# A change to a kernel

A Trainium2 kernel in Tile for eight cores. Each change is traced through the code before it is run; then its result is given, and at the end why.

## The inputs

From the reference program:

~~~python
kernel_name = 'mk_perceiver_d1_seqx_r2_40a6de'
~~~

The reference program's inputs, by name, type and shape, before any split over the cores:

~~~text
x: bfloat16 [4, 128, 512]
ctx_1024: bfloat16 [4, 2048, 512]
L0_xattn_Wq: bfloat16 [512, 512]
L0_xattn_bq: bfloat16 [512]
L0_xattn_Wk: bfloat16 [512, 512]
L0_xattn_bk: bfloat16 [512]
L0_xattn_Wv: bfloat16 [512, 512]
L0_xattn_bv: bfloat16 [512]
L0_xattn_Wo: bfloat16 [512, 512]
L0_xattn_bo: bfloat16 [512]
L0_attn_Wq: bfloat16 [512, 512]
L0_attn_Wk: bfloat16 [512, 512]
L0_attn_Wv: bfloat16 [512, 512]
L0_attn_Eq: bfloat16 [129, 32]
L0_attn_Ek: bfloat16 [129, 32]
L0_attn_Ev: bfloat16 [129, 32]
L0_ffn_Wq: bfloat16 [512, 512]
L0_ffn_bq: bfloat16 [512]
L0_ffn_Wk: bfloat16 [512, 512]
L0_ffn_bk: bfloat16 [512]
L0_ffn_Wv: bfloat16 [512, 512]
L0_ffn_bv: bfloat16 [512]
L0_ffn_Wp: bfloat16 [512, 512]
L0_ffn_bp: bfloat16 [512]
L0_ffn_Wr: bfloat16 [15, 512]
L0_ffn_br: bfloat16 [15]
L0_ffn_Ws: bfloat16 [2, 512]
L0_ffn_bs: bfloat16 [2]
L0_ffn_temperature: bfloat16 [16, 1, 1]
L0_ffn_query_embedding: bfloat16 [16, 1, 32]
~~~

## The kernel

This version passes the check below. Parts that the changes do not touch are left out, as marked.

~~~python
import math
import concourse.bass as bass
import concourse.tile as tile
from concourse import mybir
from concourse.libnrt import PhysicalAddress, get_dma_mask_from_physical, logical_to_physical_core_id
from concourse.kernels.custom_comms.operand import DstId, remote_transfer
from concourse.kernels.custom_comms.mesh import (
    tile_mesh_allgather_device,
    tile_mesh_alltoall_device,
)
BF = mybir.dt.bfloat16
F32 = mybir.dt.float32
ALU = mybir.AluOpType
ACT = mybir.ActivationFunctionType
AX = mybir.AxisListType
GROUPS = [list(range(8))]
BAD_BELOW = 16383.5
SC = 1.0 / math.sqrt(32.0)
# ... lines 19 to 43 left out
def kernel(tc, ins, outs):
    nc = tc.nc
    PE, DVE, SA, PO, SP = nc.tensor, nc.vector, nc.scalar, nc.gpsimd, nc.sync
# ... lines 47 to 51 left out
    def alltoall(cc, sem, dst, src):
        for arm in tc.SwitchCoreId([mybir.EngineType.Pool], n=512):
            me, pas, masks, _ = routes(arm)
            cc.remote_dma_fused([
                remote_transfer(dst_ids=[DstId(rid=pas[r].rid, pnc=pas[r].pnc)], dma_engine_mask=masks[r],
                                remote_sem=sem.sem, src=src(r), dst=dst[:, me])
                for r in range(8)])
        cc.wait_inc(sem, 16, acquire=[dst[:]])
    with tc.sbuf_pool(name="const", bufs=1) as cp, \
            tc.sbuf_pool(name="dbl", bufs=2) as dp, \
            tc.manual_schedule(engines={mybir.EngineType.PE, mybir.EngineType.DVE, mybir.EngineType.Activation}):
        s1_cm = tc.sbuf_pool(name="s1", bufs=1)
        s1 = s1_cm.__enter__()
        class Late:
            after = None
            def dma_start(self, **kw):
                d = nc.sync.dma_start(**kw)
                tc.add_manual_dep(d.ins, self.after, mybir.DependencyInfo(mybir.DependencyClass.Sync,
                                                                          mybir.DependencyReason.SCHED_ONLY))
                return d
        LT = Late()
        def load_w(name, cols=512, eng=SP):
            t = cp.tile([128, 4, cols], BF, name=name + "_sb")
            eng.dma_start(out=t[:], in_=ins[name].rearrange("(c p) n -> p c n", p=128))
            return t
        def load_bc(name, n, parts=128, eng=SP):
            t = cp.tile([parts, n], BF, name=name + "_bc")
            eng.dma_start(out=t[:], in_=ins[name].rearrange("(o n) -> o n", o=1).to_broadcast([parts, n]))
            return t
        def load_pp(name, eng=SP):
            t = cp.tile([128, 4], BF, name=name + "_pp")
            with nc.allow_non_contiguous_dma(reason="bias"):
                eng.dma_start(out=t[:], in_=ins[name].rearrange("(c p) -> p c", p=128))
            tf = cp.tile([128, 4], F32, name=name + "_ppf")
            PO.tensor_copy(out=tf[:], in_=t[:])
            return tf
# ... lines 88 to 93 stand in the diff
        PO.memset(ident[:], 1.0)
        PO.affine_select(out=ident[:], in_=ident[:], compare_op=ALU.is_equal, fill=0.0, base=0,
                         pattern=[[-1, 128]], channel_multiplier=1)
        selk = cp.tile([128, 256], BF, name="selk")
        selk1 = cp.tile([1, 256], BF, name="selk1")
        selq = cp.tile([128, 256], BF, name="selq")
        selq1 = cp.tile([1, 256], BF, name="selq1")
        PO.memset(selk[:], 1.0)
        PO.affine_select(out=selk[:], in_=selk[:], compare_op=ALU.is_equal, fill=0.0, base=-191,
                         pattern=[[1, 256]], channel_multiplier=1)
        PO.memset(selk[0:1, 191:256], 1.0)
        PO.memset(selk1[:], 0.0)
        PO.memset(selk1[:, 0:64], 1.0)
        PO.memset(selq[:], 1.0)
        PO.affine_select(out=selq[:], in_=selq[:], compare_op=ALU.is_equal, fill=0.0, base=63,
                         pattern=[[-1, 256]], channel_multiplier=1)
# ... lines 110 to 115 stand in the diff
        wq_x = load_w("L0_xattn_Wq")
        bq_x = load_pp("L0_xattn_bq", SA)
        bk_x = load_pp("L0_xattn_bk", SA)
        wk_x = load_w("L0_xattn_Wk")
        SP.dma_start(out=ctx_sb[:, 4:8, :], in_=cview[:, 1])
        ev_d = nc.dram_tensor("ev_ext", [256, 32], BF)
        evt = cp.tile([128, 128, 32], BF, name="evt")
        nc.scalar.preload_act_table_set("natural_log_exp_and_others")
        ones1 = cp.tile([1, 128], BF, name="ones1")
        PO.memset(ones1[:], 1.0)
        zer = cp.tile([128, 512], BF, name="zer")
        DVE.memset(zer[:], 0.0)
        def layernorm(dst, src, n, eng=DVE):
            st = dp.tile([128, 6], F32, name="ln_st")
            mv = dp.tile([128, 2], F32, name="ln_mv")
            rs = dp.tile([128, 1], F32, name="ln_rs")
            DVE.bn_stats(out=st[:n], in_=src)
            DVE.bn_aggr(out=mv[:n], in_=st[:n])
            SA.activation(out=rs[:n], in_=mv[:n, 1:2], func=ACT.Ln, bias=epst[:n])
# ... lines 135 to 141 stand in the diff
            if evn[0] % 2:
                SA.copy(out=out, in_=in_)
            else:
                DVE.tensor_copy(out=out, in_=in_)
        with tc.psum_pool(name="ps1", bufs=3) as pp, tc.psum_pool(name="ps1s", bufs=2) as sp_, \
                tc.psum_pool(name="ps1d", bufs=1) as dpp:
            wm = pp.tile([128, 512], F32, name="pa")
            for j in range(8):
                PE.matmul(wm[:], lhsT=zer[:, 0:128], rhs=zer[:], start=True, stop=True)
            ctxT = s1.tile([128, 4, 8, 128], BF, name="ctxT")
            def ctx_transpose(t):
                pt = pp.tile([128, 4, 128], BF, name="pa")
                for c in range(4):
                    PE.transpose(out=pt[:, c, :], in_=ctx_sb[:, t, c * 128:(c + 1) * 128], identity=ident[:])
                (SA.copy if t in (1, 5, 7) else DVE.tensor_copy)(out=ctxT[:, :, t, :], in_=pt[:])
            xn = s1.tile([128, 512], BF, name="xn")
            layernorm(xn[:], xb_sb[:], 128)
            for t in range(2):
                ctx_transpose(t)
            xnT = s1.tile([128, 4, 128], BF, name="xnT")
            pt = pp.tile([128, 4, 128], BF, name="pa")
            for c in range(4):
                PE.transpose(out=pt[:, c, :], in_=xn[:, c * 128:(c + 1) * 128], identity=ident[:])
            DVE.tensor_copy(out=xnT[:], in_=pt[:])
            for t in range(2, 4):
                ctx_transpose(t)
            ps = pp.tile([128, 4, 64], F32, name="pa")
            for m in range(4):
                for c in range(4):
                    PE.matmul(ps[:, m, :], lhsT=wq_x[:, c, m * 128:(m + 1) * 128],
                              rhs=xnT[:, c, bass.ds(half * 64, 64)],
                              start=(m == 0 and c == 0), stop=c == 3, skip_group_check=True)
            qT = s1.tile([128, 4, 64], BF, name="qT")
            qdone = DVE.tensor_add(out=qT[:], in0=ps[:], in1=bq_x[:].unsqueeze(2).to_broadcast([128, 4, 64]))
            qall = cp.tile([128, 8, 256], BF, name="qall")
            tile_mesh_allgather_device(tc, qall[:], qT[:].rearrange("p m q -> p (m q)"), "R p f -> S p R f",
                                       replica_groups=GROUPS)
# ... lines 179 to 181 left out
            ek = cp.tile([128, 32], BF, name="ek")
            eq = cp.tile([128, 32], BF, name="eq")
            ek1 = cp.tile([1, 32], BF, name="ek1")
            eq1 = cp.tile([1, 32], BF, name="eq1")
            LT.dma_start(out=ek[:], in_=ins["L0_attn_Ek"][0:128, :])
            LT.dma_start(out=eq[:], in_=ins["L0_attn_Eq"][0:128, :])
            LT.dma_start(out=ek1[:], in_=ins["L0_attn_Ek"][128:129, :])
            LT.dma_start(out=eq1[:], in_=ins["L0_attn_Eq"][128:129, :])
# ... lines 190 to 193 left out
            wo_x = load_w("L0_xattn_Wo", eng=LT)
            bo_x = load_bc("L0_xattn_bo", 512, eng=LT)
            wq_a = load_w("L0_attn_Wq", 256, LT)
            wk_a = load_w("L0_attn_Wk", 256, LT)
            wv_a = load_w("L0_attn_Wv", 256, LT)
            wf = {n: load_w("L0_ffn_W" + n, eng=LT) for n in "qkvp"}
            bq_f = load_bc("L0_ffn_bq", 512, 64, LT)
            bk_fb = cp.tile([128, 4], BF, name="bk_fb")
            with nc.allow_non_contiguous_dma(reason="bias"):
                LT.dma_start(out=bk_fb[:], in_=ins["L0_ffn_bk"].rearrange("(c p) -> p c", p=128))
# ... lines 204 to 206 left out
            LT.dma_start(out=brs[:, 0:15], in_=ins["L0_ffn_br"].rearrange("(o n) -> o n", o=1).to_broadcast([64, 15]))
            LT.dma_start(out=brs[:, 15:17], in_=ins["L0_ffn_bs"].rearrange("(o n) -> o n", o=1).to_broadcast([64, 2]))
# ... lines 209 to 211 left out
            temp = cp.tile([64, 16], BF, name="temp")
            LT.dma_start(out=temp[:], in_=ins["L0_ffn_temperature"].rearrange("h a b -> (a b) h").to_broadcast([64, 16]))
            qe = cp.tile([64, 512], BF, name="qe")
            LT.dma_start(out=qe[:], in_=ins["L0_ffn_query_embedding"].rearrange("h a d -> a (h d)").to_broadcast([64, 512]))
            kT = s1.tile([128, 4, 8, 128], BF, name="kT")
            def kproj(kc, m):
                ps = pp.tile([128, 512], F32, name="pa")
                for c in range(4):
                    PE.matmul(ps[:], lhsT=wk_x[:, c, m * 128:(m + 1) * 128],
                              rhs=ctxT[:, c, kc * 4:(kc + 1) * 4, :], start=c == 0, stop=c == 3)
                dst = kT[:, m, kc * 4:(kc + 1) * 4, :].rearrange("p b k -> p (b k)")
                if m % 2 and (kc or m == 1):
                    SA.activation(out=dst, in_=ps[:], func=ACT.Identity, bias=bk_x[:, m:m + 1], scale=1.0)
                else:
                    DVE.tensor_scalar(out=dst, in0=ps[:], scalar1=bk_x[:, m:m + 1], scalar2=None, op0=ALU.add)
            v = s1.tile([128, 8, 512], BF, name="v")
            def vproj(t):
                ps = pp.tile([128, 512], F32, name="pa")
                for c in range(4):
                    PE.matmul(ps[:], lhsT=ctxT[:, c, t, :], rhs=wv_x[:, c, :], start=c == 0, stop=c == 3)
                DVE.tensor_add(out=v[:, t, :], in0=ps[:], in1=bv_x[:])
# ... lines 233 to 237 left out
            def scores(i):
                u, t = divmod(i, 4)
                qh, kc = divmod(u, 2)
# ... lines 241 to 244 left out
                SA.activation(out=e, in_=s[:].rearrange("p i m b q -> p (i m b q)"), func=ACT.Exp, scale=SC)
                if u < 3:
                    eh = dp.tile([128, 512], BF, name="eh%d" % (i % 2))
                    PO.tensor_add(out=eh[:], in0=e[:, 0:512], in1=e[:, 512:1024])
# ... lines 249 to 254 left out
            def density(i):
                u, t = divmod(i, 4)
                n = 4 if u < 3 else 16
                if t == 0:
                    dens[u] = dpp.tile([128, 64], F32, name="den_ps") if u < 3 else pp.tile([128, 64], F32, name="pa")
                for j in range(n):
                    PE.matmul(dens[u][:], lhsT=ident[:], rhs=et[i][:, j * 64:(j + 1) * 64],
# ... lines 262 to 265 left out
            PO.memset(onesc[:], 1.0)
            okf = [cp.tile([128, 2, 64], F32, name="okf%d" % k) for k in range(2)]
            def score_mm(s, u, t):
                qh, kc = divmod(u, 2)
                mp, ip = divmod(t, 2)
                for mm in range(2):
                    m = mp * 2 + mm
                    for b in range(4):
                        for j in range(2):
                            r = 32 * (ip * 2 + j)
                            PE.matmul(s[:, j, mm, b, :], lhsT=kT[r:r + 32, m, kc * 4 + b, :],
                                      rhs=qall[r:r + 32, b * 2 + qh, m * 64:(m + 1) * 64],
                                      start=(mm == 0 and b == 0), stop=True, skip_group_check=True)
            def flags(u):
                qh, kc = divmod(u, 2)
                f = okf[qh][:, kc, :]
                DVE.tensor_scalar(out=f, in0=dens[u][:], scalar1=1e-25, scalar2=None, op0=ALU.is_ge)
                DVE.scalar_tensor_tensor(out=f, in0=dens[u][:], scalar=1e30, in1=f, op0=ALU.is_le, op1=ALU.mult)
            def verdict(qh):
                fc = pp.tile([1, 128], F32, name="pa")
                PE.matmul(fc[:], lhsT=onesc[:], rhs=okf[qh][:].rearrange("p k q -> p (k q)"), start=True, stop=True)
                cnt = cp.tile([1, 1], F32, name="cnt%d" % qh)
                bad = cp.tile([1, 1], mybir.dt.int32, name="bad%d" % qh)
                DVE.tensor_reduce(out=cnt[:], in_=fc[:], axis=AX.X, op=ALU.add)
                DVE.tensor_scalar(out=bad[:], in0=cnt[:], scalar1=BAD_BELOW, scalar2=None, op0=ALU.is_lt)
                return bad
            def guard(qh, bad):
                reg = nc.values_load(bad[0:1, 0:1], min_val=0, max_val=1)
                with tc.If(reg != 0, preferred_fallthrough_block=False):
                    safe(qh)
# ... lines 296 to 300 left out
            def safe(qh):
# ... lines 302 to 304 left out
                of = osb[qh][:].rearrange("p b g q -> p (b g q)")
# ... lines 306 to 309 left out
                def four(n):
                    kc, m, b = n // 16, (n // 4) % 4, n % 4
                    for i in range(4):
                        r = slice(32 * i, 32 * i + 32)
                        DVE.tensor_copy(out=qm[r, i, :], in_=qf[r, bass.ds(b * 512 + m * 64 + qh * 256, 64)])
# ... lines 315 to 317 left out
                s = pp.tile([128, 4, 64], F32, name="pa")
# ... lines 319 to 321 left out
                with tc.For_i(0, 32) as n:
                    mx = mf[:, bass.ds((n // 16) * 64, 64)]
                    four(n)
                    DVE.tensor_reduce(out=red[:], in_=s[:].rearrange("p i q -> p q i"), axis=AX.X, op=ALU.max)
                    DVE.tensor_max(out=mx, in0=mx, in1=red[:])
                with tc.For_i(0, 32) as n:
# ... lines 328 to 331 left out
                    DVE.tensor_sub(out=sf[:], in0=s[:], in1=mx.unsqueeze(1).to_broadcast([128, 4, 64]))
                    SA.activation(out=sf[:], in_=sf[:], func=ACT.Exp, scale=SC)
                    DVE.tensor_copy(out=heads(off + qh * 8192), in_=sf[:])
                    DVE.tensor_reduce(out=red[:], in_=sf[:].rearrange("p i q -> p q i"), axis=AX.X, op=ALU.add)
                    DVE.tensor_add(out=dn, in0=dn, in1=red[:])
                DVE.reciprocal(out=dsm[:], in_=dsm[:])
                for kc in range(2):
                    e = Eall[:, (qh * 2 + kc) * 4096:(qh * 2 + kc + 1) * 4096].rearrange("p (n q) -> p n q", q=64)
                    DVE.tensor_mul(out=e, in0=e, in1=dsm[:, kc:kc + 1, :].to_broadcast([128, 64, 64]))
                with tc.For_i(0, 16) as n:
                    m, b = n // 4, n % 4
                    po = s
                    for kc in range(2):
                        PE.matmul(po[:], lhsT=vf[:, bass.ds(b * 512 + m * 128 + kc * 2048, 128)],
                                  rhs=heads((m // 2) * 2048 + (m % 2) * 256 + b * 64 + (qh * 2 + kc) * 4096),
                                  start=kc == 0, stop=kc == 1)
                    for i in range(4):
                        r = slice(32 * i, 32 * i + 32)
                        SA.copy(out=of[r, bass.ds(b * 256 + m * 64, 64)], in_=po[r, i, :])
            def norm(u):
                flags(u)
                rb = dp.tile([128, 1, 64], BF, name="rb%d" % (u % 2))
                with nc.allow_low_precision(reason="attention weights are bf16"):
                    DVE.reciprocal(out=rb[:, 0, :], in_=dens[u][:])
                for t in range(4):
                    muls.append((E[u][:, t].rearrange("p i m b q -> p (i m b) q"), rb))
            muls = []
            def mul(n):
                for _ in range(n):
                    e, rb = muls.pop(0)
                    DVE.tensor_mul(out=e, in0=e, in1=rb[:].to_broadcast([128, 16, 64]))
            pos = {}
            def pv(qh, mp, kcs):
                if kcs[0] == 0:
                    pos[mp] = pp.tile([128, 2, 4, 64], F32, name="pa")
                po = pos[mp]
                for kc in kcs:
                    for b in range(4):
                        for mm in range(2):
                            for i in range(4):
                                h = (mp * 2 + mm) * 4 + i
                                PE.matmul(po[32 * i:32 * i + 32, mm, b, :],
                                          lhsT=v[:, kc * 4 + b, h * 32:h * 32 + 32],
                                          rhs=E[qh * 2 + kc][:, mp * 2 + i // 2, i % 2, mm, b, :],
                                          start=(kc == 0 and b == 0 and mm == 0), stop=True, skip_group_check=True)
                if kcs[-1] == 0:
                    return
                dst = osb[qh][:, :, mp * 2:mp * 2 + 2, :].rearrange("p b m q -> p m b q")
# ... lines 380 to 392 stand in the diff
                pt = pp.tile([128, 4, 32], BF, name="pa")
# ... lines 394 to 412 stand in the diff
                              skip_group_check=True)
                    PE.matmul(pv_[:, j, :], lhsT=selk1[:, j * 128:(j + 1) * 128], rhs=ev1[:], start=False, stop=True,
# ... lines 415 to 429 stand in the diff
                    fill[3 + t] = [lambda t=t: vproj(2 * t), lambda t=t: vproj(2 * t + 1)]
                fill[7] = [lambda: pv(0, 0, (0, 1)), lambda: pv(0, 1, (0, 1))]
                reg = {}
                for p in range(8):
                    scores(2 * p)
                    scores(2 * p + 1)
                    if p == 6:
                        reg[0] = verdict(0)
                    if p == 7:
                        mul(3)
                        density(12)
                        density(13)
                        mul(1)
                    if p < 7 and p > 0:
                        quarter(2 * p - 2)
                        quarter(2 * p - 1)
                    for j, f in enumerate(fill[p]):
                        if p >= 3 and p < 7 and j == 0:
                            mul(1)
                        f()
                        if p < 7 and p > 0 and j == 0:
                            density(2 * p - 2)
                            density(2 * p - 1)
                    if p >= 3 and p < 7:
                        mul(1)
                density(14)
                density(15)
                mul(4)
                guard(0, reg[0])
                alltoall(cc, cc.sems[0], orx[0], lambda r: osb[0][:, r // 2].rearrange("p g q -> p (g q)"))
                pv(1, 0, (0,))
                pv(1, 1, (0,))
                reg[1] = verdict(1)
# ... lines 463 to 596 stand in the diff
        DVE.tensor_add(out=x2[:], in0=aall[:, bass.ds(bidx * 2, 2), :].rearrange("p r f -> p (r f)"), in1=x1[:])
        x2b = wp.tile([128, 512], BF, name="x2b")
        PO.tensor_copy(out=x2b[:], in_=x2[:])
        fin = wp.tile([64, 512], BF, name="fin")
        with tc.psum_pool(name="ps3", bufs=1) as pp:
            x2n = wp.tile([128, 512], BF, name="x2n")
            layernorm(x2n[:], x2[:], 128)
            x2T = wp.tile([128, 4, 128], BF, name="x2T")
            pt = pp.tile([128, 4, 128], BF, name="p_a")
            for c in range(4):
                PE.transpose(out=pt[:, c, :], in_=x2n[:, c * 128:(c + 1) * 128], identity=ident[:])
            SA.copy(out=x2T[:], in_=pt[:])
            qp = pp.tile([64, 512], F32, name="p_b")
            off = half * 64
            for c in range(4):
                PE.matmul(qp[:], lhsT=x2T[:, c, bass.ds(off, 64)], rhs=wfT["q"][:, c, :], start=c == 0, stop=c == 3)
            q3 = wp.tile([64, 16, 32], F32, name="q3")
            DVE.tensor_add(out=q3[:].rearrange("p h d -> p (h d)"), in0=qp[:], in1=bq_f[:])
            sq = wp.tile([64, 16, 32], F32, name="sq")
            DVE.tensor_mul(out=sq[:], in0=q3[:], in1=q3[:])
            nrm = wp.tile([64, 16], F32, name="nrm")
            DVE.tensor_reduce(out=nrm[:], in_=sq[:], axis=AX.X, op=ALU.add)
            SA.activation(out=nrm[:], in_=nrm[:], func=ACT.Ln)
            SA.activation(out=nrm[:], in_=nrm[:], func=ACT.Exp, scale=-0.5)
            DVE.tensor_mul(out=nrm[:], in0=nrm[:], in1=csc[:])
            DVE.tensor_mul(out=q3[:], in0=q3[:], in1=nrm[:].unsqueeze(2).to_broadcast([64, 16, 32]))
            q3b = wp.tile([64, 512], BF, name="q3b")
            DVE.tensor_add(out=q3b[:].rearrange("p (h d) -> p h d", h=16), in0=q3[:], in1=qes[:])
            kp = pp.tile([128, 4, 128], F32, name="p_c")
            for m in range(4):
                for c in range(4):
                    PE.matmul(kp[:, m, :], lhsT=wfT["k"][:, c, m * 128:(m + 1) * 128], rhs=x2T[:, c, :],
                              start=(m == 0 and c == 0), stop=c == 3, skip_group_check=True)
            k3T = wp.tile([128, 4, 128], BF, name="k3T")
            for m in range(4):
                SA.activation(out=k3T[:, m, :], in_=kp[:, m, :], func=ACT.Identity, bias=bk_f[:, m:m + 1], scale=1.0)
            vp = pp.tile([128, 512], F32, name="p_d")
            for c in range(4):
                PE.matmul(vp[:], lhsT=x2T[:, c, :], rhs=wfT["v"][:, c, :], start=c == 0, stop=c == 3)
# ... lines 636 to 638 left out
            pt = pp.tile([128, 4, 64], BF, name="p_a")
            for c in range(4):
                PE.transpose(out=pt[:, c, :], in_=q3b[:, c * 128:(c + 1) * 128], identity=ident[0:64, 0:64])
            SA.copy(out=q3T[:], in_=pt[:])
            sc3 = [pp.tile([128, 2, 128], F32, name="p_s%d" % i) for i in range(4)]
            for c in range(4):
                hh, j = c // 2, c % 2
                for i in range(4):
                    PE.matmul(sc3[i][hh * 64:hh * 64 + 64, j, :], lhsT=q3T[32 * i:32 * i + 32, c, :],
                              rhs=k3T[32 * i:32 * i + 32, c, :], start=j == 0, stop=True, skip_group_check=True)
# ... lines 649 to 651 left out
            ptp = pp.tile([128, 8, 128], BF, name="p_b")
            for i in range(4):
                DVE.tensor_reduce(out=nm3[:, i, :], in_=sc3[i][:], axis=AX.X, op=ALU.max, negate=True)
                for j in range(2):
                    SA.activation(out=P3[:, i, j, :], in_=sc3[i][:, j, :], func=ACT.Exp, bias=nm3[:, i, j:j + 1],
                                  scale=1.0, accum_out=ss3[:, i, j:j + 1])
                    PE.transpose(out=ptp[:, i * 2 + j, :], in_=P3[:, i, j, :], identity=ident[:])
            PT3 = wp.tile([128, 8, 128], BF, name="PT3")
            DVE.tensor_copy(out=PT3[:], in_=ptp[:])
            rs3 = wp.tile([128, 2, 4], F32, name="rs3")
            DVE.reciprocal(out=rs3[:], in_=ss3[:].rearrange("p i j -> p j i"))
            av = pp.tile([128, 8, 32], F32, name="p_c")
            for hh in range(2):
                for j in range(2):
                    for i in range(4):
                        h = (hh * 2 + j) * 4 + i
                        PE.matmul(av[hh * 64:hh * 64 + 64, j * 4 + i, :], lhsT=PT3[:, i * 2 + j, hh * 64:hh * 64 + 64],
                                  rhs=v3[:, h * 32:(h + 1) * 32], start=(j == 0 and i == 0), stop=True,
                                  skip_group_check=True)
            hn = wp.tile([128, 2, 128], BF, name="hn")
            DVE.tensor_mul(out=hn[:].rearrange("p j (i d) -> p (j i) d", i=4), in0=av[:],
                           in1=rs3[:].rearrange("p j i -> p (j i)").unsqueeze(2).to_broadcast([128, 8, 32]))
            pt = pp.tile([128, 2, 128], BF, name="p_a")
            for j in range(2):
                PE.transpose(out=pt[:, j, :], in_=hn[:, j, :], identity=ident[:])
            hT = wp.tile([128, 2, 128], BF, name="hT")
            DVE.tensor_copy(out=hT[:], in_=pt[:])
            gp = pp.tile([64, 17], F32, name="p_d")
# ... lines 680 to 682 left out
            op = pp.tile([64, 512], F32, name="p_b")
            for c in range(4):
                hh, j = c // 2, c % 2
                PE.matmul(op[:], lhsT=hT[:, j, hh * 64:hh * 64 + 64], rhs=wfT["p"][:, c, :], start=c == 0, stop=c == 3)
            xo = pp.tile([64, 512], F32, name="p_s0")
            PE.matmul(xo[:], lhsT=ident[:, bass.ds(off, 64)], rhs=x2b[:], start=True, stop=True)
# ... lines 689 to 695 left out
            DVE.tensor_reduce(out=gm[:, 0:1], in_=gl[:, 0:15], axis=AX.X, op=ALU.max, negate=True)
            DVE.tensor_reduce(out=gm[:, 1:2], in_=gl[:, 15:17], axis=AX.X, op=ALU.max, negate=True)
            SA.activation(out=ge[:, 0:15], in_=gl[:, 0:15], func=ACT.Exp, bias=gm[:, 0:1], accum_out=gs[:, 0:1])
            SA.activation(out=ge[:, 15:17], in_=gl[:, 15:17], func=ACT.Exp, bias=gm[:, 1:2], accum_out=gs[:, 1:2])
            gr = wp.tile([64, 2], F32, name="gr")
            DVE.reciprocal(out=gr[:], in_=gs[:])
# ... lines 702 to 704 left out
            DVE.tensor_reduce(out=t3[:], in_=t8[:, 0:3], axis=AX.X, op=ALU.add)
            sw = wp.tile([64, 2], F32, name="sw")
            DVE.tensor_scalar(out=sw[:], in0=ge[:, 15:17], scalar1=gr[:, 1:2], scalar2=None, op0=ALU.mult)
            rt = wp.tile([64, 1], F32, name="rt")
            DVE.tensor_scalar(out=rt[:], in0=t3[:], scalar1=gr[:, 0:1], scalar2=3.0, op0=ALU.mult, op1=ALU.mult)
            DVE.tensor_mul(out=rt[:], in0=rt[:], in1=sw[:, 1:2])
            g_ = wp.tile([64, 1], F32, name="g_")
            DVE.scalar_tensor_tensor(out=g_[:], in0=sw[:, 0:1], scalar=sw[:, 0:1], in1=rt[:], op0=ALU.mult, op1=ALU.add)
            DVE.tensor_scalar(out=g_[:], in0=g_[:], scalar1=2.0, scalar2=None, op0=ALU.mult)
            DVE.scalar_tensor_tensor(out=fin[:], in0=op[:], scalar=g_[:], in1=xres[:], op0=ALU.mult, op1=ALU.add)
        fall = wp.tile([64, 8, 512], BF, name="fall")
        tile_mesh_allgather_device(tc, fall[:], fin[:], "R p f -> S p R f", replica_groups=GROUPS)
        SP.dma_start(out=out_d.rearrange("b (t l) d -> l (b t) d", t=2), in_=fall[:])
        wp_cm.__exit__(None, None, None)
~~~

## The check

Each version is built for the chip and then run in the instruction-level simulator with its race detector on. The run must end, and the outputs must be finite and agree with the reference within bounds. A version can fail by a data race, a semaphore race, a deadlock, NaN or inf, wrong values, a read of memory that it has not written, or a refusal by the build. The simulator fills memory that was never written with NaN and refuses most reads of bytes that still belong to an earlier tile. Tile gives a tile its slot at its first write; tiles of one tag take their slots in the order in which the code first writes them, while other ready work may be reordered; a deadlock over slots is found when the kernel is built. The race detector takes semaphore waits and drains, with what follows from them, as order. Queue order serves between TensorE's matmuls and transposes, except in the row-tile case below; on another engine it does not order a compute instruction's write after an earlier compute instruction's read, whatever the distance. It also counts as data races, when nothing orders them, two engines on one PSUM bank and 32-partition quadrant, reads included; two matmuls from different row tiles of one tiling mode into one bank and quadrant; and two Pool instructions in which different Q7 cores both read or both write the same 16 partitions, the cores being counted from each operand's start partition. A wait on an engine's compute instruction covers its earlier compute instructions. Most reads of SBUF or PSUM bytes last written under another tensor's name are refused, padding included.

## Change 1, to the kernel above

~~~diff
--- before.py
+++ after.py
@@ -88,6 +88,11 @@
         xb_sb = cp.tile([128, 512], BF, name="xb_sb")
         ctx_sb = s1.tile([128, 8, 512], BF, name="ctx_sb")
         cview = ctx_d.rearrange("b (c k) d -> k c b d", k=128)
+        repl = cp.tile([128, 4, 4, 32], BF, name="repl")
+        qb = cp.tile([128, 32, 4, 8], BF, name="qb")
+        kb = cp.tile([128, 32, 4, 8], BF, name="kb")
+        onb = cp.tile([128, 4], BF, name="onb")
+        v2 = cp.tile([128, 8, 33], BF, name="v2")
         epst = cp.tile([128, 1], F32, name="epst")
         PO.memset(epst[:], 1e-5)
         ident = cp.tile([128, 128], BF, name="ident")
@@ -110,6 +115,13 @@
         PO.memset(selq[0:1, 0:64], 1.0)
         PO.memset(selq1[:], 0.0)
         PO.memset(selq1[:, 191:256], 1.0)
+        PO.tensor_copy(out=repl[:], in_=ident[:].rearrange("p (i d) -> p i d", i=4).unsqueeze(2).to_broadcast([128, 4, 4, 32]))
+        PO.memset(onb[:], 0.0)
+        for g in range(4):
+            PO.memset(onb[32 * g:32 * g + 32, g:g + 1], 1.0)
+        PO.memset(qb[:], 0.0)
+        PO.memset(kb[:], 0.0)
+        PO.memset(v2[:], 1.0)
         SA.dma_start(out=ctx_sb[:, 0:2, :], in_=cview[:, 0, 0:2])
         SP.dma_start(out=xb_sb[:], in_=xf_d)
         SP.dma_start(out=ctx_sb[:, 2:4, :], in_=cview[:, 0, 2:4])
@@ -135,7 +147,7 @@
             SA.activation(out=rs[:n], in_=rs[:n], func=ACT.Exp, scale=-0.5)
             DVE.tensor_scalar(out=dst, in0=src, scalar1=mv[:n, 0:1], scalar2=rs[:n], op0=ALU.subtract, op1=ALU.mult)
         osb = [cp.tile([128, 4, 4, 64], BF, name="osb%d" % k) for k in range(2)]
-        orx = [cp.tile([128, 8, 256 if k == 0 else 128], BF, name="orx%d" % k) for k in range(3)]
+        orx = [cp.tile([128, 8, 256], BF, name="orx%d" % k) for k in range(2)]
         evn = [0]
         def evac(out, in_):
             evn[0] += 1
@@ -380,13 +392,15 @@
                 SA.copy(out=dst, in_=po[:])
             wfT = {n: cp.tile([128, 4, 512], BF, name="wfT_" + n) for n in "qkvp"}
             wrsT = cp.tile([128, 4, 17], BF, name="wrsT")
-            def wprep(n, c, act=False):
-                pt = pp.tile([128, 512], BF, name="pa")
+            def wprep(n, c, act=None, pool=None):
+                pt = (pool or pp).tile([128, 512], BF, name="pa" if pool is None else "p_w")
                 for o in range(4):
                     PE.transpose(out=pt[:, o * 128:(o + 1) * 128], in_=wf[n][:, o, c * 128:(c + 1) * 128],
                                  identity=ident[:])
                 if act:
                     SA.copy(out=wfT[n][:, c, :], in_=pt[:])
+                elif act is False:
+                    DVE.tensor_copy(out=wfT[n][:, c, :], in_=pt[:])
                 else:
                     evac(wfT[n][:, c, :], pt[:])
             def wrprep():
@@ -394,19 +408,29 @@
                 for c in range(4):
                     PE.transpose(out=pt[:, c, 0:17], in_=wrs[:, c * 128:(c + 1) * 128], identity=ident[0:17, 0:17])
                 DVE.tensor_copy(out=wrsT[:], in_=pt[:, :, 0:17])
-            ekx = cp.tile([64, 256], BF, name="ekx")
-            eqx = cp.tile([32, 256], BF, name="eqx")
+            ekx = cp.tile([128, 256], BF, name="ekx")
+            eqx = cp.tile([128, 256], BF, name="eqx")
+            pex = cp.tile([128, 256], BF, name="pex")
+            post = cp.tile([128, 128], F32, name="post")
+            def table(t0, t1, sel, sel1):
+                ps = pp.tile([128, 256], F32, name="pa")
+                for g in range(4):
+                    o = ps[32 * g:32 * g + 32, 3:256]
+                    PE.matmul(o, lhsT=t0[:], rhs=sel[:, 3 - g:256 - g], start=True, stop=False, skip_group_check=True)
+                    PE.matmul(o, lhsT=t1[:], rhs=sel1[:, 3 - g:256 - g], start=False, stop=True, skip_group_check=True)
+                return ps
             def tables():
-                pe_ = pp.tile([32, 2, 256], F32, name="pa")
-                pq_ = pp.tile([32, 256], F32, name="pa")
-                PE.matmul(pe_[:, 0, :], lhsT=ek[:], rhs=selk[:], start=True, stop=False, skip_group_check=True)
-                PE.matmul(pe_[:, 0, :], lhsT=ek1[:], rhs=selk1[:], start=False, stop=True, skip_group_check=True)
-                PE.matmul(pe_[:, 1, :], lhsT=eq[:], rhs=selk[:], start=False, stop=False, skip_group_check=True)
-                PE.matmul(pe_[:, 1, :], lhsT=eq1[:], rhs=selk1[:], start=False, stop=True, skip_group_check=True)
-                PE.matmul(pq_[:], lhsT=eq[:], rhs=selq[:], start=True, stop=False)
-                PE.matmul(pq_[:], lhsT=eq1[:], rhs=selq1[:], start=False, stop=True)
-                DVE.tensor_copy(out=ekx[0:32, :], in_=pe_[:, 0, :])
-                DVE.tensor_copy(out=eqx[:], in_=pq_[:])
+                ps = table(ek, ek1, selk, selk1)
+                DVE.tensor_copy(out=ekx[:, 3:256], in_=ps[:, 3:256])
+                ps = table(eq, eq1, selk, selk1)
+                DVE.tensor_mul(out=pex[:, 3:256], in0=ps[:, 3:256], in1=ekx[:, 3:256])
+                ps = table(eq, eq1, selq, selq1)
+                SA.copy(out=eqx[:, 3:256], in_=ps[:, 3:256])
+                pp_ = pp.tile([128, 128], F32, name="pa")
+                for n in range(32):
+                    PE.matmul(pp_[:, 4 * n:4 * n + 4], lhsT=pex[:, 127 - 4 * n:255 - 4 * n], rhs=onb[:], start=n == 0,
+                              stop=True, skip_group_check=True)
+                SA.copy(out=post[:], in_=pp_[:])
                 pv_ = pp.tile([128, 2, 32], F32, name="pa")
                 for j in range(2):
                     PE.matmul(pv_[:, j, :], lhsT=selk[:, j * 128:(j + 1) * 128], rhs=ev[:], start=j == 0, stop=False,
@@ -415,15 +439,12 @@
                               skip_group_check=True)
                 evx = cp.tile([128, 2, 32], BF, name="evx")
                 DVE.tensor_copy(out=evx[:], in_=pv_[:])
-                eqr = cp.tile([32, 256], F32, name="eqr")
-                DVE.tensor_copy(out=eqr[:], in_=pe_[:, 1, :])
-                DVE.tensor_mul(out=ekx[32:64, :], in0=pe_[:, 0, :], in1=eqr[:])
                 SP.dma_start(out=ev_d.rearrange("(j p) d -> p j d", p=128), in_=evx[:])
                 SP.dma_start(out=evt[:].rearrange("p l d -> p (l d)"),
                              in_=bass.AP(ev_d[:, :].tensor, 0, [[32, 128], [1, 4096]]))
             for m in range(3):
                 kproj(0, m)
-            with tc.collective(replica_groups=GROUPS, shared_outs=[o[:] for o in orx], sems=3) as cc:
+            with tc.collective(replica_groups=GROUPS, shared_outs=[o[:] for o in orx], sems=2) as cc:
                 fill = {0: [lambda: kproj(0, 3)] + [lambda t=t: ctx_transpose(t) for t in range(4, 8)],
                         1: [lambda: kproj(1, 0), lambda: kproj(1, 1)], 2: [lambda: kproj(1, 2), lambda: kproj(1, 3)]}
                 for t in range(4):
@@ -463,134 +484,155 @@
                 pv(1, 0, (1,))
                 pv(1, 1, (1,))
                 guard(1, reg[1])
-                alltoall(cc, cc.sems[1], orx[1], lambda r: osb[1][:, r // 2, 0:2].rearrange("p g q -> p (g q)"))
-                alltoall(cc, cc.sems[2], orx[2], lambda r: osb[1][:, r // 2, 2:4].rearrange("p g q -> p (g q)"))
+                alltoall(cc, cc.sems[1], orx[1], lambda r: osb[1][:, r // 2].rearrange("p g q -> p (g q)"))
             tables()
             wrprep()
-            for n in "qkvp":
-                for c in range(4):
-                    wprep(n, c)
+            sp0 = cp.tile([64, 16], F32, name="sp0")
+            sp1 = cp.tile([64, 16], F32, name="sp1")
+            SA.activation(out=sp0[:], in_=temp[:], func=ACT.Abs)
+            SA.activation(out=sp1[:], in_=sp0[:], func=ACT.Exp, scale=-1.0)
+            SA.activation(out=sp0[:], in_=sp1[:], func=ACT.Ln, bias=1.0)
+            DVE.scalar_tensor_tensor(out=sp1[:], in0=temp[:], scalar=0.0, in1=sp0[:], op0=ALU.max, op1=ALU.add)
+            csc = cp.tile([64, 16], F32, name="csc")
+            DVE.tensor_scalar(out=csc[:], in0=sp1[:], scalar1=SC, scalar2=None, op0=ALU.mult)
+            qes = cp.tile([64, 16, 32], F32, name="qes")
+            PO.tensor_mul(out=qes[:], in0=qe[:].rearrange("p (h d) -> p h d", h=16),
+                          in1=csc[:].unsqueeze(2).to_broadcast([64, 16, 32]))
+            bk_f = cp.tile([128, 4], F32, name="bk_f")
+            DVE.tensor_copy(out=bk_f[:], in_=bk_fb[:])
+            for c in range(4):
+                wprep("q", c)
         s1_cm.__exit__(None, None, None)
         wp_cm = tc.sbuf_pool(name="work", bufs=1)
         wp = wp_cm.__enter__()
-        sp0 = cp.tile([64, 16], F32, name="sp0")
-        sp1 = cp.tile([64, 16], F32, name="sp1")
-        SA.activation(out=sp0[:], in_=temp[:], func=ACT.Abs)
-        SA.activation(out=sp1[:], in_=sp0[:], func=ACT.Exp, scale=-1.0)
-        SA.activation(out=sp0[:], in_=sp1[:], func=ACT.Ln, bias=1.0)
-        DVE.scalar_tensor_tensor(out=sp1[:], in0=temp[:], scalar=0.0, in1=sp0[:], op0=ALU.max, op1=ALU.add)
-        csc = cp.tile([64, 16], F32, name="csc")
-        DVE.tensor_scalar(out=csc[:], in0=sp1[:], scalar1=SC, scalar2=None, op0=ALU.mult)
-        qes = cp.tile([64, 16, 32], F32, name="qes")
-        DVE.tensor_mul(out=qes[:], in0=qe[:].rearrange("p (h d) -> p h d", h=16),
-                       in1=csc[:].unsqueeze(2).to_broadcast([64, 16, 32]))
-        xbo = cp.tile([128, 512], F32, name="xbo")
-        DVE.tensor_add(out=xbo[:], in0=xb_sb[:], in1=bo_x[:])
-        bk_f = cp.tile([128, 4], F32, name="bk_f")
-        DVE.tensor_copy(out=bk_f[:], in_=bk_fb[:])
         x1 = wp.tile([128, 512], F32, name="x1")
         aout = wp.tile([128, 256], BF, name="aout")
         with tc.psum_pool(name="ps2", bufs=1) as pp:
+            x1p = pp.tile([128, 512], F32, name="p_c")
+            PE.matmul(x1p[:], lhsT=ident[:], rhs=xb_sb[:], start=True, stop=False)
+            PE.matmul(x1p[:], lhsT=ones1[:], rhs=bo_x[0:1, :], start=False, stop=False)
             oT = wp.tile([128, 4, 128], BF, name="oT")
             osum = [pp.tile([128, 4, 64], F32, name=n) for n in ("p_a", "p_b")]
-            for k, (qh, g0) in enumerate(((0, 0), (1, 0), (1, 2))):
-                w = orx[k].shape[2]
-                o = osum[qh][:].rearrange("p g q -> p (g q)")[:, g0 * 64:g0 * 64 + w]
+            for qh in range(2):
                 for r in range(8):
-                    PE.matmul(o, lhsT=ident[:], rhs=orx[k][:, r, :], start=(r == 0 and g0 == 0), stop=r == 7,
-                              skip_group_check=True)
-                ng = w // 64
-                DVE.tensor_copy(out=oT[:, g0:g0 + ng, qh * 64:(qh + 1) * 64], in_=osum[qh][:, g0:g0 + ng, :])
-            x1p = pp.tile([128, 512], F32, name="p_c")
-            for c in range(4):
-                PE.matmul(x1p[:], lhsT=oT[:, c, :], rhs=wo_x[:, c, :], start=c == 0, stop=c == 3)
-            DVE.tensor_add(out=x1[:], in0=x1p[:], in1=xbo[:])
+                    PE.matmul(osum[qh][:].rearrange("p g q -> p (g q)"), lhsT=ident[:], rhs=orx[qh][:, r, :],
+                              start=r == 0, stop=r == 7)
+                if qh == 0:
+                    DVE.tensor_copy(out=oT[:, :, 0:64], in_=osum[0][:])
+            DVE.tensor_copy(out=oT[:, 0:2, 64:128], in_=osum[1][:, 0:2])
+            SA.copy(out=oT[:, 2:4, 64:128], in_=osum[1][:, 2:4])
+            for c in range(4):
+                PE.matmul(x1p[:], lhsT=oT[:, c, :], rhs=wo_x[:, c, :], start=False, stop=c == 3)
             x1n = wp.tile([128, 512], BF, name="x1n")
-            layernorm(x1n[:], x1[:], 128)
+            for c in range(4):
+                wprep("k", c, True, pp)
+                if c == 0:
+                    layernorm(x1n[:], x1p[:], 128)
+                    SA.copy(out=x1[:], in_=x1p[:])
             x1T = wp.tile([128, 4, 128], BF, name="x1T")
             pt = pp.tile([128, 4, 128], BF, name="p_a")
             for c in range(4):
                 PE.transpose(out=pt[:, c, :], in_=x1n[:, c * 128:(c + 1) * 128], identity=ident[:])
-            SA.copy(out=x1T[:], in_=pt[:])
-            q2 = wp.tile([64, 8, 128], BF, name="q2")
-            k2 = wp.tile([32, 8, 128], BF, name="k2")
-            PO.memset(q2[32:64], 1.0)
-            for (w, dst, nm) in ((wq_a, q2, "p_b"), (wk_a, k2, "p_c")):
+            DVE.tensor_copy(out=x1T[:, 0:2], in_=pt[:, 0:2])
+            SA.copy(out=x1T[:, 2:4], in_=pt[:, 2:4])
+            qn = wp.tile([128, 2, 128], BF, name="qn")
+            kn = wp.tile([128, 2, 128], BF, name="kn")
+            for (w, dst, nm) in ((wq_a, qn, "p_b"), (wk_a, kn, "p_c")):
                 ps = pp.tile([128, 2, 128], F32, name=nm)
                 for m in range(2):
                     for c in range(4):
                         PE.matmul(ps[:, m, :], lhsT=w[:, c, m * 128:(m + 1) * 128], rhs=x1T[:, c, :],
                                   start=(m == 0 and c == 0), stop=c == 3, skip_group_check=True)
-                dv = dst[0:32].rearrange("p (m i) l -> p i m l", i=4)
+                if dst is qn:
+                    DVE.tensor_copy(out=dst[:], in_=ps[:])
+                else:
+                    SA.copy(out=dst[:], in_=ps[:])
+            for (src, dst, nm) in ((qn, qb, "p_rk"), (kn, kb, "p_lg")):
+                ps = pp.tile([128, 4, 2, 128], F32, name=nm)
                 for i in range(4):
-                    if i % 2:
-                        SA.copy(out=dv[:, i], in_=ps[32 * i:32 * i + 32])
+                    PE.matmul(ps[:, i].rearrange("p m l -> p (m l)"), lhsT=repl[:, i].rearrange("p g d -> p (g d)"),
+                              rhs=src[:].rearrange("p m l -> p (m l)"), start=i % 2 == 0, stop=True, skip_group_check=True)
+                for g in range(4):
+                    r = slice(32 * g, 32 * g + 32)
+                    o = dst[r, :, g, :].rearrange("p n h -> p h n")
+                    i_ = ps[r].rearrange("p i m (n g) -> p (i m) n g", g=4)[:, :, :, g]
+                    if g % 2:
+                        SA.copy(out=o, in_=i_)
                     else:
-                        DVE.tensor_copy(out=dv[:, i], in_=ps[32 * i:32 * i + 32])
+                        DVE.tensor_copy(out=o, in_=i_)
             vps = pp.tile([128, 256], F32, name="p_a")
             for c in range(4):
                 PE.matmul(vps[:], lhsT=x1T[:, c, :], rhs=wv_a[:, c, :], start=c == 0, stop=c == 3)
-            v2 = wp.tile([128, 256], BF, name="v2")
-            SA.copy(out=v2[:], in_=vps[:])
             rk_ps = pp.tile([128, 128, 8], F32, name="p_rk")
-            for l in range(128):
-                PE.matmul(rk_ps[:, l, :], lhsT=ekx[:, 127 - l:255 - l], rhs=q2[:, :, l],
-                          start=l % 64 == 0, stop=True, skip_group_check=True)
+            for n in range(32):
+                PE.matmul(rk_ps[:, 4 * n:4 * n + 4, :], lhsT=ekx[:, 127 - 4 * n:255 - 4 * n], rhs=qb[:, n],
+                          start=n % 16 == 0, stop=True, skip_group_check=True)
             rk = wp.tile([128, 8, 128], BF, name="rk")
             for j in range(2):
-                o = rk[:, :, j * 64:(j + 1) * 64]
-                i_ = rk_ps[:, j * 64:(j + 1) * 64, :].rearrange("m l h -> m h l")
-                if j:
+                DVE.tensor_add(out=rk[:, :, j * 64:(j + 1) * 64],
+                               in0=rk_ps[:, j * 64:(j + 1) * 64, :].rearrange("m l h -> m h l"),
+                               in1=post[:, j * 64:(j + 1) * 64].unsqueeze(1).to_broadcast([128, 8, 64]))
+            lg = pp.tile([128, 128, 8], F32, name="p_lg")
+            for n in range(32):
+                PE.matmul(lg[:, 4 * n:4 * n + 4, :], lhsT=eqx[:, 127 - 4 * n:255 - 4 * n], rhs=kb[:, n],
+                          start=n % 16 == 0, stop=False, skip_group_check=True)
+            for i in range(4):
+                r = slice(32 * i, 32 * i + 32)
+                for j in range(2):
+                    for m in range(2):
+                        PE.matmul(lg[:, j * 64:(j + 1) * 64, i * 2 + m], lhsT=qn[r, m, :],
+                                  rhs=kn[r, m, j * 64:(j + 1) * 64], start=False, stop=False, skip_group_check=True)
+            SA.copy(out=v2[:, :, 0:32], in_=vps[:].rearrange("p (h d) -> p h d", h=8))
+            mx2 = wp.tile([128, 2, 8], F32, name="mx2")
+            for j in range(2):
+                for h in range(8):
+                    PE.matmul(lg[:, j * 64:(j + 1) * 64, h], lhsT=rk[:, h, :], rhs=ident[:, j * 64:(j + 1) * 64],
+                              start=False, stop=True, skip_group_check=True)
+                DVE.tensor_reduce(out=mx2[:, j, :], in_=lg[:, j * 64:(j + 1) * 64, :].rearrange("l m h -> l h m"),
+                                  axis=AX.X, op=ALU.max)
+            DVE.tensor_max(out=mx2[:, 0, :], in0=mx2[:, 0, :], in1=mx2[:, 1, :])
+            P2 = wp.tile([128, 8, 128], BF, name="P2")
+            PT = wp.tile([128, 8, 128], BF, name="PT")
+            ptp = [pp.tile([128, 4, 128], BF, name=n) for n in ("p_b", "p_c")]
+            lm = [wp.tile([128, 4, 128], F32, name="lm%d" % k) for k in range(2)]
+            wprep("v", 0, True, pp)
+            for k in range(2):
+                h4 = slice(4 * k, 4 * k + 4)
+                DVE.tensor_sub(out=lm[k][:], in0=lg[:, :, h4].rearrange("l m h -> l h m"),
+                               in1=mx2[:, 0, h4].unsqueeze(2).to_broadcast([128, 4, 128]))
+                SA.activation(out=P2[:, h4, :], in_=lm[k][:], func=ACT.Exp, scale=SC)
+                for h in range(4):
+                    PE.transpose(out=ptp[k][:, h, :], in_=P2[:, 4 * k + h, :], identity=ident[:])
+                DVE.tensor_copy(out=PT[:, h4, :], in_=ptp[k][:])
+            rv_ps = pp.tile([128, 32, 4, 8], F32, name="p_rk")
+            for n in range(32):
+                PE.matmul(rv_ps[:, n].rearrange("p g h -> p h g"),
+                          lhsT=evt[:, 124 - 4 * n:128 - 4 * n, :].rearrange("m l d -> m (l d)"),
+                          rhs=PT[:, :, 4 * n:4 * n + 4], start=n % 16 == 0, stop=True, skip_group_check=True)
+            av = pp.tile([128, 8, 33], F32, name="p_a")
+            for i in range(4):
+                for m in range(2):
+                    PE.matmul(av[:, m * 4 + i, :], lhsT=PT[:, i * 2 + m, :], rhs=v2[:, m * 4 + i, :],
+                              start=(i == 0 and m == 0), stop=False, skip_group_check=True)
+            rv = wp.tile([32, 8, 128], BF, name="rv")
+            for g in range(4):
+                r = slice(96 - 32 * g, 128 - 32 * g)
+                o = rv[:].rearrange("d h (n g) -> d h n g", g=4)[:, :, :, g]
+                i_ = rv_ps[r, :, g, :].rearrange("d n h -> d h n")
+                if g % 2:
                     SA.copy(out=o, in_=i_)
                 else:
                     DVE.tensor_copy(out=o, in_=i_)
-            lg = pp.tile([128, 128, 8], F32, name="p_lg")
-            for m in range(128):
-                PE.matmul(lg[:, m, :], lhsT=eqx[:, 127 - m:255 - m], rhs=k2[:, :, m],
-                          start=m % 64 == 0, stop=False, skip_group_check=True)
-            for h in range(8):
-                for j in range(2):
-                    PE.matmul(lg[:, j * 64:(j + 1) * 64, h], lhsT=q2[0:32, h, :], rhs=k2[:, h, j * 64:(j + 1) * 64],
-                              start=False, stop=False, skip_group_check=True)
-            for h in range(8):
-                for j in range(2):
-                    PE.matmul(lg[:, j * 64:(j + 1) * 64, h], lhsT=rk[:, h, :], rhs=ident[:, j * 64:(j + 1) * 64],
-                              start=False, stop=True, skip_group_check=True)
-            nmx = wp.tile([128, 8], F32, name="nmx")
-            DVE.tensor_reduce(out=nmx[:], in_=lg[:].rearrange("l m h -> l h m"), axis=AX.X, op=ALU.max)
-            DVE.tensor_scalar(out=nmx[:], in0=nmx[:], scalar1=-SC, scalar2=None, op0=ALU.mult)
-            ssum = wp.tile([128, 8], F32, name="ssum")
-            P2 = wp.tile([128, 8, 128], BF, name="P2")
-            PT = wp.tile([128, 8, 128], BF, name="PT")
-            ptp = pp.tile([128, 8, 128], BF, name="p_b")
-            for h in range(8):
-                SA.activation(out=P2[:, h, :], in_=lg[:, :, h], func=ACT.Exp, bias=nmx[:, h:h + 1], scale=SC,
-                              accum_out=ssum[:, h:h + 1])
-                PE.transpose(out=ptp[:, h, :], in_=P2[:, h, :], identity=ident[:])
-            DVE.tensor_copy(out=PT[:], in_=ptp[:])
+            for i in range(4):
+                for m in range(2):
+                    PE.matmul(av[:, m * 4 + i, 0:32], lhsT=rv[:, i * 2 + m, :], rhs=ident[0:32, 0:32], start=False,
+                              stop=True, skip_group_check=True)
             rss = wp.tile([128, 8], F32, name="rss")
-            DVE.reciprocal(out=rss[:], in_=ssum[:])
-            rv_ps = pp.tile([32, 128, 8], F32, name="p_rk")
-            for l in range(128):
-                PE.matmul(rv_ps[:, l, :], lhsT=evt[:, 127 - l, :], rhs=PT[:, :, l], start=l % 64 == 0, stop=True,
-                          skip_group_check=True)
-            rv = wp.tile([32, 8, 128], BF, name="rv")
-            for j in range(2):
-                o = rv[:, :, j * 64:(j + 1) * 64]
-                i_ = rv_ps[:, j * 64:(j + 1) * 64, :].rearrange("m l h -> m h l")
-                if j:
-                    SA.copy(out=o, in_=i_)
-                else:
-                    DVE.tensor_copy(out=o, in_=i_)
-            av = pp.tile([128, 8, 32], F32, name="p_a")
-            for h in range(8):
-                PE.matmul(av[:, h, :], lhsT=PT[:, h, :], rhs=v2[:, h * 32:(h + 1) * 32], start=h == 0, stop=False,
-                          skip_group_check=True)
-            for h in range(8):
-                PE.matmul(av[:, h, :], lhsT=rv[:, h, :], rhs=ident[0:32, 0:32], start=False, stop=True,
-                          skip_group_check=True)
-            DVE.tensor_mul(out=aout[:].rearrange("p (h d) -> p h d", h=8), in0=av[:],
+            DVE.reciprocal(out=rss[:], in_=av[:, :, 32])
+            DVE.tensor_mul(out=aout[:].rearrange("p (h d) -> p h d", h=8), in0=av[:, :, 0:32],
                            in1=rss[:].unsqueeze(2).to_broadcast([128, 8, 32]))
+            for n, c in (("v", 1), ("v", 2), ("v", 3), ("p", 0), ("p", 1), ("p", 2), ("p", 3)):
+                wprep(n, c, c % 2 == 0, pp)
         aall = wp.tile([128, 8, 256], BF, name="aall")
         tile_mesh_allgather_device(tc, aall[:], aout[:], "R p f -> S p R f", replica_groups=GROUPS)
         x2 = wp.tile([128, 512], F32, name="x2")
~~~

### Trace

1. The hunks in order.
   - Setup tiles `repl`, `qb`, `kb`, `onb`, `v2` are added in `cp`, with Pool memsets and a copy to fill them.
   - `orx` goes from three buffers to two of [128,8,256], with `sems=2` and one second `alltoall`.
   - `wprep` gains `pool` (tag `p_w`) and an `act is False` branch.
   - `tables` builds `ekx`, `eqx`, `pex` as four shifted 32-row groups, and `post`.
   - The softplus and `qes` work moves up; only the `q` `wprep` calls stay in ps1.
   - ps2 is rewritten: x1p accumulates residual and bias, then block-diagonal `qb`/`kb`, four-token matmuls for `rk_ps`, `lg` and `rv_ps`, a ones column in `v2`, and `wprep` on `p_w`.

2. PSUM space in ps2 at bufs=1: `p_a`, `p_b`, `p_c` and `p_w` take one bank each (the largest `p_a` tile is 8*33*4 = 1056 B). `p_rk` and `p_lg` are 4096 B, two banks each. The sum is 8 banks, so it fits. Write order per tag: `p_a` osum[0], pt, vps, av; `p_c` x1p, wk's ps, ptp[1]; `p_rk` q's ps, rk_ps, rv_ps; `p_lg` k's ps, lg. Every tile has its last reader in the code before its successor's first write, so no slot cycle appears.

3. Pool setup. `PO.memset(onb[:], 0.0)` is followed by `PO.memset(onb[32 * g:32 * g + 32, g:g + 1], 1.0)`. At g=1 the operand starts at partition 32, so core 0 writes 32-47, which core 2 wrote in the full memset. The Trainium skill, in its GPSIMD page, says consecutive Pool instructions are no barrier between cores. The overlapping bytes give Tile a dependency to act on, but `PO.memset(qb[:], 0.0)` afterwards has core 2 on partitions 32-47 with no shared tile. Is anything waiting there? No printed line forces a wait, so this is a possible Pool race that the print leaves open.

4. Tables. Are columns 0:3 of `ekx` ever read? They are never written. Reads are `127 - 4 * n:255 - 4 * n`: n=0 gives 127:255, n=16 gives 63:191, n=31 gives 3:131. Column 3 is the lowest, so no unwritten byte is read. For group g, `sel[:, 3 - g:256 - g]` is 253 columns, matching 3:256. Column 127-4n+m of group g is selection column 127-(4n+g)+m, which is the old 127-l+m. The four groups sit in four quadrants, so each `start=True` clears only its own quadrant. The K=1 matmul is always row tile 0 in its mode. `post` column 4n+g picks rows 32g.. through `onb`, replacing the old 32:64 rows of ones.

5. The collective: `orx[0]` and `orx[1]` each meet one semaphore, and `osb[1][:, r // 2]` is [128,4,64] = 256 columns. Shapes agree, with one increment of 16 to meet per semaphore as before.

6. x1p: `ident` times `xb_sb`, then `ones1` by `bo_x[0:1, :]`, then four `wo_x` matmuls with start False. All cover 512 columns of one bank and start=True comes first only. `layernorm` on DVE and `SA.copy(out=x1[:], in_=x1p[:])` read the same bank from two engines, as do the two evacuations of osum[1] and of `pt`. Tile serializes two engines on one bank within a tensor, which orders these.

7. `qb` values: `repl[:, i]` sends rows 32i+d to all four groups, and ps[i,m,l] is copied to slot h=i*2+m, token 4n+g, rows 32g.. only. Off-diagonal blocks hold the zeros of the memset. `rk_ps[:, 4 * n:4 * n + 4, :]` is 128 B per n, 16 per bank, with start at n=0 and n=16. `v2` and `av` use m*4+i with PT slot i*2+m, so heads agree. For `rv_ps`, evt row 124-4n+a equals 127-l when a=3-g, hence rows 96-32g. That is consistent with `r`.

8. `lg`. First 32 K=128 matmuls with `eqx`, 16 per bank. Then
   `r = slice(32 * i, 32 * i + 32)` and `PE.matmul(lg[:, j * 64:(j + 1) * 64, i * 2 + m], lhsT=qn[r, m, :], rhs=kn[r, m, j * 64:(j + 1) * 64], start=False, ...)`.
   By hand: i=0 reads partitions 0-31, row tile 0; j=0 writes tokens 0-63 at byte range 0..2047, bank 0 of the tile, all 128 partitions; j=1 writes bank 1. i=1 reads partitions 32-63, row tile 32, and j=0 writes bank 0 again, columns of slots 2 and 3. i=3, row tile 96, does likewise with slots 6 and 7.

9. Can these overlap? All sixteen have K=32 and M=128, so one tiling mode with four row tiles, and the output covers every quadrant. The Trainium skill's PSUM page says different row tiles may not access the same PSUM bank at the same time, software must keep them apart, and two such writes raise a collision or give silently wrong sums. Distinct columns do not help, since the unit is bank and quadrant.

10. Does any wait separate i=0 from i=1? Between them stand only other K=32 matmuls on PE, into the other bank. `qn` and `kn` were complete before i=0, so i=1 brings no new wait on another engine. Tile gives two TensorE instructions only queue order, which does not serve across row tiles. Contrast the surviving `scores` matmuls, where `s[:, j, mm, b, :]` gives each row tile j its own 2048 B, and `sc3[i]` is a tile per row tile. The old code used `q2[0:32, h, :]` for all heads, always row tile 0. The new form loses that, so the suspicion stands.

11. Remaining places. The `rk` matmuls are K=128. `rv` in the final `av` loop sits at partitions 0-31, row tile 0 only. `mx2` for j=0 reads bank 0 while PE fills bank 1. `lm`, `P2` and `PT` are written before being read. The new DVE operations take at most one PSUM input, and the moved `PO.tensor_mul` uses SBUF only.

12. Weighing: shapes, indices, slots and initialisation hold. The certain fault is the unordered row tiles 0, 32, 64 and 96 writing the same `lg` bank, met on any schedule; the Pool partition question of step 3, if it counts, is the same class. The forecast is a data race by PSUM bank conflict.

Verdict before the run: it fails with a data race (chance of passing: 5 in 100).

### Result

The version failed with a data race.

~~~text
concourse.bass_interp.WorkerRaceCondition: Worker process crashed during simulation: 1 (exit code 1), 2 (exit code 1), 3 (exit code 1), 4 (exit code 1), 5 (exit code 1), 6 (exit code 1), 7 (exit code 1), 8 (exit code 1)
Worker 1 raised bass_rust.PsumBankConflict: PSUM bank conflict (core 0): PE WRITE(p_lg_2683) and the earlier PE WRITE(p_lg_2683) both use PSUM bank 6, partitions 0-31, and nothing orders them: the earlier instruction is PE instruction #1930 and engine PE is only synchronized with PE instructions through #1790. PSUM collision: two Tensor Engine matmuls from different row tiles (stationary operands at SBUF partitions 0 and 32, tiling mode 32x128) write the same PSUM bank quadrant (partitions 0-127 and 0-127) without ordering. The PE array runs different row tiles of one tiling mode concurrently; [cut]
Prior Instruction I-2717 :  PE Matmult out=[dt.float32@p_lg_2683_set+1:[[1024, 128], [8, 64]]] in=[dt.bfloat16@kn_2603_set+128:[[256, 32], [1, 64]], dt.bfloat16@qn_2602_set+128:[[256, 32], [1, 128]]] start_tensor_calc=False stop_tensor_calc=False tile_size=(32, 128) tile_position=(0, 0) ldweights=False  layer=timed_kernel
Current Instruction I-2720 :  PE Matmult out=[dt.float32@p_lg_2683_set+2:[[1024, 128], [8, 64]]] in=[dt.bfloat16@kn_2603_set+8192:[[256, 32], [1, 64]], dt.bfloat16@qn_2602_set+8192:[[256, 32], [1, 128]]] start_tensor_calc=False stop_tensor_calc=False tile_size=(32, 128) tile_position=(32, 0) ldweights=False  layer=timed_kernel
Prior Instruction Traceback:
File "kernel.py", line 583, in kernel
PE.matmul(lg[:, j * 64:(j + 1) * 64, i * 2 + m], lhsT=qn[r, m, :],
~~~

## Trying a fix

Steps 8 to 10 found this. Instruction #1930 (`I-2720`, slot 2, stationary partition 32) follows `I-2717` (slot 1, partition 0) into bank 6; both run in mode 32x128, and PE is synchronized only through #1790. The score products need one row tile.

~~~diff
--- before.py
+++ after.py
@@ -538,4 +538,5 @@
             qn = wp.tile([128, 2, 128], BF, name="qn")
             kn = wp.tile([128, 2, 128], BF, name="kn")
+            qrep = wp.tile([128, 8, 128], BF, name="qrep")
             for (w, dst, nm) in ((wq_a, qn, "p_b"), (wk_a, kn, "p_c")):
                 ps = pp.tile([128, 2, 128], F32, name=nm)
@@ -553,4 +554,6 @@
                     PE.matmul(ps[:, i].rearrange("p m l -> p (m l)"), lhsT=repl[:, i].rearrange("p g d -> p (g d)"),
                               rhs=src[:].rearrange("p m l -> p (m l)"), start=i % 2 == 0, stop=True, skip_group_check=True)
+                if dst is qb:
+                    SA.copy(out=qrep[:], in_=ps[:].rearrange("p i m l -> p (i m) l"))
                 for g in range(4):
                     r = slice(32 * g, 32 * g + 32)
@@ -577,10 +580,9 @@
                 PE.matmul(lg[:, 4 * n:4 * n + 4, :], lhsT=eqx[:, 127 - 4 * n:255 - 4 * n], rhs=kb[:, n],
                           start=n % 16 == 0, stop=False, skip_group_check=True)
-            for i in range(4):
-                r = slice(32 * i, 32 * i + 32)
+            kbt = kb[:].rearrange("p n g h -> p (n g) h")
+            for h in range(8):
                 for j in range(2):
-                    for m in range(2):
-                        PE.matmul(lg[:, j * 64:(j + 1) * 64, i * 2 + m], lhsT=qn[r, m, :],
-                                  rhs=kn[r, m, j * 64:(j + 1) * 64], start=False, stop=False, skip_group_check=True)
+                    PE.matmul(lg[:, j * 64:(j + 1) * 64, h], lhsT=qrep[:, h, :], rhs=kbt[:, j * 64:(j + 1) * 64, h],
+                              start=False, stop=False, skip_group_check=True)
             SA.copy(out=v2[:, :, 0:32], in_=vps[:].rearrange("p (h d) -> p h d", h=8))
             mx2 = wp.tile([128, 2, 8], F32, name="mx2")
~~~

All sixteen score matmuls now have K=128. Each token column of `kb` is zero outside its own 32-row group, and the repeated query there gives the same 32 products, so the values hold. The new tile takes 2048 bytes per partition in the work pool, likely available after `s1` closes. Its PSUM read precedes the successor's first write to `p_rk`. The main risk is a fault in the later attention or evacuation code that the race hid. Chance of passing: 80 in 100.

The patched version passed the check.

The pass confirms the cure: all sixteen score matmuls contract over 128 rows and share one row position; the patched version was not run on a chip. It gives up the 32-row slices and adds a `qrep` tile and a copy of the query products. No other printed place needs mending: `score_mm` and `sc3` separate their row tiles by bank. The try ties #1930 to `I-2720`; "the earlier instruction is PE instruction #1930" makes it `I-2717`. Its "likely available" space rested on left-out lines.

## Why change 1 failed

The rule is the one in the Trainium skill's PSUM page: different row tiles of one tiling mode may not write one bank and quadrant unordered; queue order between TensorE instructions does not serve there. Before the change, `q2[0:32, h, :]` kept every head on row tile 0. The fault is real on a chip too: that page measured the collision error at four or more columns per matmul, and these have 64.

The trace in hindsight. Steps 8 to 10 decided it and hold: they name the row tiles, the shared bank and the missing wait. Step 3 left a doubt about Pool memsets on shared partitions. The patched version keeps those memsets unchanged and passes, so the check does not object to them; that alone does not show what orders them. Step 6's reliance on Tile for two engines on one bank also survives in the patched version. No deciding step rested on left-out lines.

To carry over. When K=128 or single-row-tile matmuls are replaced by 32-row slices at several start partitions, check that no two row tiles write the same PSUM bank and 32-partition quadrant, or that something beyond PE queue order separates them.
